# Replicating the per-token gate sums across partitions by a vector block transpose and a DRAM round trip instead of PE transposes through PSUM

A Trainium2 kernel in raw Bass, reviewed for correctness before it was run.

## The reference

~~~python
import numpy as np
import jax
import jax.numpy as jnp
def _softmax(x, axis=-1):
    return jax.nn.softmax(x, axis=axis)
def _gelu(x):
    return jax.nn.gelu(x, approximate=True)
def _silu(x):
    return jax.nn.silu(x)
def _sigmoid(x):
    return jax.nn.sigmoid(x)
def _layernorm(x, axis=-1, eps=1e-05):
    m = jnp.mean(x, axis=axis, keepdims=True)
    v = jnp.var(x, axis=axis, keepdims=True)
    return (x - m) / jnp.sqrt(v + eps)
def _scatter_add(tgt, idx, src, axis=0):
    return tgt.at[idx].add(src)
def _segment_sum(src, seg, n):
    return jax.ops.segment_sum(src, seg, n)
kernel_name = 'mk_seq_preln_d1_jaxref_r4_d938a2'
def setup_inputs(seed: int=0):
    np.random.seed(seed)
    _w = jnp.asarray
    def _L0_attn_setup():
        import jax, jax.numpy as jnp
        import numpy as np
        H = 1024
        D = H // 4
        key = jax.random.key(seed)
        k1, k2, k3, k4, k5 = jax.random.split(key, 5)
        x = jax.random.normal(k1, (4, 1024, H), dtype=jnp.float32)
        s_in = 1.0 / np.sqrt(H)
        Wqkv = jax.random.normal(k2, (H, 3 * D), dtype=jnp.float32) * s_in
        bqkv = jax.random.normal(k3, (3 * D,), dtype=jnp.float32) * 0.01
        Wo = jax.random.normal(k4, (D, H), dtype=jnp.float32) * (1.0 / np.sqrt(D))
        bo = jax.random.normal(k5, (H,), dtype=jnp.float32) * 0.01
        return {'x': x, 'Wqkv': Wqkv, 'bqkv': bqkv, 'Wo': Wo, 'bo': bo}
    _L0_attn_in = _L0_attn_setup()
    def _L0_ffn_setup():
        import jax, jax.numpy as jnp
        import numpy as np
        HID, INT, LAT, NE, K = (1024, 2048, 512, 8, 2)
        LN_EPS = 1e-05
        def _layernorm(x, gamma, beta):
            mu = jnp.mean(x, axis=-1, keepdims=True)
            var = jnp.var(x, axis=-1, keepdims=True)
            return (x - mu) * jax.lax.rsqrt(var + LN_EPS) * gamma + beta
        key = jax.random.key(seed)
        ks = jax.random.split(key, 8)
        s = lambda d: 1.0 / np.sqrt(d)
        return {'hidden_states': jax.random.normal(ks[0], (4, 512, HID), jnp.float32), 'gate_w': jax.random.normal(ks[1], (HID, NE), jnp.float32) * s(HID), 'up_w': jax.random.normal(ks[2], (HID, INT), jnp.float32) * s(HID), 'down_w': jax.random.normal(ks[3], (INT, HID), jnp.float32) * s(INT), 'fc1_w': jax.random.normal(ks[4], (HID, LAT), jnp.float32) * s(HID), 'fc2_w': jax.random.normal(ks[5], (LAT, HID), jnp.float32) * s(LAT), 'expert_w': jax.random.normal(ks[6], (LAT, LAT), jnp.float32), 'ln_gamma': jnp.ones((HID,), jnp.float32), 'ln_beta': jnp.zeros((HID,), jnp.float32)}
    _L0_ffn_in = _L0_ffn_setup()
    _d = {'L0_attn_x': _L0_attn_in['x'], 'L0_attn_Wqkv': _L0_attn_in['Wqkv'], 'L0_attn_bqkv': _L0_attn_in['bqkv'], 'L0_attn_Wo': _L0_attn_in['Wo'], 'L0_attn_bo': _L0_attn_in['bo'], 'L0_ffn_gate_w': _L0_ffn_in['gate_w'], 'L0_ffn_up_w': _L0_ffn_in['up_w'], 'L0_ffn_down_w': _L0_ffn_in['down_w'], 'L0_ffn_fc1_w': _L0_ffn_in['fc1_w'], 'L0_ffn_fc2_w': _L0_ffn_in['fc2_w'], 'L0_ffn_expert_w': _L0_ffn_in['expert_w'], 'L0_ffn_ln_gamma': _L0_ffn_in['ln_gamma'], 'L0_ffn_ln_beta': _L0_ffn_in['ln_beta']}
    _x0 = _d['L0_attn_x']
    _d['L0_attn_x'] = jax.random.normal(jax.random.fold_in(jax.random.key(seed), 1), (2, 2048, 1024), dtype=_x0.dtype)
    del _x0
    return _d
def reference(L0_attn_x, L0_attn_Wqkv, L0_attn_bqkv, L0_attn_Wo, L0_attn_bo, L0_ffn_gate_w, L0_ffn_up_w, L0_ffn_down_w, L0_ffn_fc1_w, L0_ffn_fc2_w, L0_ffn_expert_w, L0_ffn_ln_gamma, L0_ffn_ln_beta):
    def _L0_attn_ref(x, Wqkv, bqkv, Wo, bo):
        import jax, jax.numpy as jnp
        import numpy as np
        H = 1024
        D = H // 4
        B, S, C = x.shape
        d = C // 4
        qkv = jnp.einsum('bsc,cf->bsf', x, Wqkv) + bqkv
        qkv = qkv.reshape(B, S, 3, d)
        q, k, v = (qkv[:, :, 0], qkv[:, :, 1], qkv[:, :, 2])
        scale = 1.0 / jnp.sqrt(jnp.float32(d)).astype(x.dtype)
        attn = jnp.einsum('bqd,bkd->bqk', q, k) * scale
        attn = jax.nn.softmax(attn, axis=-1)
        out = jnp.einsum('bqk,bkd->bqd', attn, v)
        return jnp.einsum('bqd,dc->bqc', out, Wo) + bo
    def _L0_ffn_ref(hidden_states, gate_w, up_w, down_w, fc1_w, fc2_w, expert_w, ln_gamma, ln_beta):
        import jax, jax.numpy as jnp
        import numpy as np
        HID, INT, LAT, NE, K = (1024, 2048, 512, 8, 2)
        LN_EPS = 1e-05
        def _layernorm(x, gamma, beta):
            mu = jnp.mean(x, axis=-1, keepdims=True)
            var = jnp.var(x, axis=-1, keepdims=True)
            return (x - mu) * jax.lax.rsqrt(var + LN_EPS) * gamma + beta
        logits = jnp.einsum('bsh,he->bse', hidden_states, gate_w)
        routing_weights, selected_experts = jax.lax.top_k(logits, K)
        h = jax.nn.relu(jnp.einsum('bsh,hi->bsi', hidden_states, up_w)) ** 2
        shared_out = jnp.einsum('bsi,ih->bsh', h, down_w)
        x_latent = jnp.einsum('bsh,hl->bsl', hidden_states, fc1_w)
        expert_out = jnp.einsum('bsl,lm->bsm', x_latent, expert_w)
        moe_out = expert_out * jnp.sum(routing_weights, axis=-1, keepdims=True)
        routed_out = jnp.einsum('bsl,lh->bsh', moe_out, fc2_w)
        return _layernorm(shared_out + routed_out, ln_gamma, ln_beta)
    x = L0_attn_x
    x = x + _L0_attn_ref(_layernorm(x, axis=-1), L0_attn_Wqkv, L0_attn_bqkv, L0_attn_Wo, L0_attn_bo)
    x = x + _L0_ffn_ref(_layernorm(x, axis=-1), L0_ffn_gate_w, L0_ffn_up_w, L0_ffn_down_w, L0_ffn_fc1_w, L0_ffn_fc2_w, L0_ffn_expert_w, L0_ffn_ln_gamma, L0_ffn_ln_beta)
    return x
_drawn_inputs = setup_inputs
def setup_inputs(seed=0):
    import zlib
    import numpy as np
    out = dict(_drawn_inputs(seed))
    spreads = {'L0_ffn_ln_gamma': (1.0, 0.2), 'L0_ffn_ln_beta': (0.0, 0.1)}
    factors = {'L0_attn_bqkv': 4.043, 'L0_attn_bo': 5.323}
    for name, (base, spread) in spreads.items():
        noise = np.random.default_rng([zlib.crc32(name.encode()), seed]).standard_normal(out[name].shape)
        drawn = base * np.exp(spread * noise) if base else spread * noise
        out[name] = jnp.asarray(drawn.astype(out[name].dtype))
    for name, factor in factors.items():
        out[name] = (out[name] * factor).astype(out[name].dtype)
    return out
~~~

## The kernel before

This version passed the check below.

Parts that the change does not touch are left out, as marked.

~~~python
from contextlib import ExitStack
import numpy as np
import concourse.bass as bass
from concourse import mybir
from concourse.alu_op_type import AluOpType as ALU
F32 = mybir.dt.float32
F32R = mybir.dt.float32r
AF = mybir.ActivationFunctionType
AX = mybir.AxisListType.X
EPS = 1e-5
KB = 1024
BASE = 1152
class Queue:
    def __init__(self, sem):
        self.sem, self.count, self.ops, self.known = sem, 0, [], {}
    def wait(self, *toks):
        for sem, val in toks:
            if self.known.get(sem.name, 0) < val:
                self.known[sem.name] = val
                self.ops.append(lambda e, s=sem, v=val: e.wait_ge(s, v))
    def put(self, fn, *toks, sig=True):
        self.wait(*toks)
# ... lines 23 to 34 left out
def transformer_layer(nc, x, wqk, wv, bqk, bv, wo, woT, bo, boc, gate, upfc, dn, expT, fc2, gamma, beta, out):
    ctx = ExitStack()
    sem = lambda name: ctx.enter_context(nc.semaphore(name))
    slab = ctx.enter_context(nc.sbuf_tensor("slab", [128, 229344 - BASE], mybir.dt.uint8))
    psum = ctx.enter_context(nc.psum_tensor("psum", [128, 4096], F32))
    def at(name, shape, dt, kb):
        return nc.alloc_sbuf_tensor_at(name, shape, dt, offset=BASE + int(kb * KB))
    def bank(b, n=512):
        return psum[:, 512 * b:512 * b + n]
    pe, act, dve, pool, sp = (Queue(sem(n)) for n in ("s_pe", "s_act", "s_dve", "s_pool", "s_sp"))
    slots = {}
    def slot(name):
        if name not in slots:
            slots[name] = Slot(sem("d_" + name))
        return slots[name]
    def dma(dst, src, sl, *toks, q=None):
        s = slot(sl)
        s.n += 16
        (q or sp).wait(*toks)
        (q or sp).ops.append(lambda e: e.dma_start(dst, src).then_inc(s.sem, 16))
        return (s.sem, s.n)
    def A(o, i, f, *toks, **kw):
        return act.put(lambda e: e.activation(o, i, f, **kw), *toks)
    def TT(o, a, b, op, *toks, q=None):
        return (q or dve).put(lambda e: e.tensor_tensor(o, a, b, op=op), *toks)
    def TS(o, a, s1, s2, op0, op1, *toks, q=None):
        return (q or dve).put(lambda e: e.tensor_scalar(o, a, s1, s2, op0=op0, op1=op1), *toks)
    def STT(o, a, s, b, op0, op1, *toks):
        return dve.put(lambda e: e.scalar_tensor_tensor(o, a, s, b, op0=op0, op1=op1), *toks)
    def CP(o, i, *toks):
        return dve.put(lambda e: e.tensor_copy(o, i), *toks)
    def mm(o, w, m, start, stop, *toks, sig=False, **kw):
        return pe.put(lambda e: e.matmul(o, w, m, start=start, stop=stop, **kw), *toks, sig=sig)
    def f(ap):
        return ap.bitcast(F32)
    class Plan:
        def __init__(self):
            self.at = {}
        def add(self, n, fn, *a):
            self.at.setdefault(n, []).append(lambda: fn(*a))
        def run(self, n):
            for fn in self.at.pop(n, ()):
                fn()
    qk_s = nc.dram_tensor("qk_s", (8, 4, 128, 512), F32).ap()
    v_s = nc.dram_tensor("v_s", (4096, 264), F32).ap()
    att_s = nc.dram_tensor("att_s", (4096, 1032), F32).ap()
    x1b_s = nc.dram_tensor("x1b_s", (4096, 1024), F32).ap()
    e2_s = nc.dram_tensor("e2_s", (2, 4, 128, 512), F32).ap()
    wu_s = nc.dram_tensor("wu_s", (7, 10, 128, 1024), F32).ap()
    wd_s = nc.dram_tensor("wd_s", (7, 10, 128, 1024), F32).ap()
    rep_s = nc.dram_tensor("rep_s", (3, 128, 1024), F32).ap()
    xT_s = nc.dram_tensor("xT_s", (8, 4, 128, 1024), F32).ap()
    def rows(t, tt):
        return slice(512 * t + 128 * tt, 512 * t + 128 * tt + 128)
    pos = [220 * KB + 736]
    def small(name, shape, dt=F32):
        t = nc.alloc_sbuf_tensor_at(name, shape, dt, offset=BASE + pos[0])
        pos[0] += (int(np.prod(shape[1:])) * 4 + 31) // 32 * 32
        assert BASE + pos[0] <= 229344
        return t
    idn = small("idn", [128, 128])
    bqs = small("bqs", [128, 4])
    pw = small("pw", [128, 4])
    st = small("st", [128, 4, 12])
    mvA, veA, rA, tA = (small(n, s) for n, s in (("mvA", [128, 4, 2]), ("veA", [128, 4]), ("rA", [128, 4]), ("tA", [128, 4])))
    mvZ, veZ, rZ, tZ = (small(n, s) for n, s in (("mvZ", [128, 4, 2]), ("veZ", [128, 4]), ("rZ", [128, 4]), ("tZ", [128, 4])))
    stz = small("stz", [128, 4, 12])
    m4 = small("m4", [128, 4])
    rinv = small("rinv", [128, 4])
    rsum = small("rsum", [128, 4])
    mx8 = small("mx8", [128, 8])
    lg = small("lg", [128, 8])
    s4 = small("s4", [128, 2, 4])
    GR = small("GR", [128, 8, 8])
    mv1 = small("mv1", [128, 32, 2])
    SG = small("SG", [128, 2, 8])
    GX = small("GX", [128, 8])
    ga, gc, gb = small("ga", [128, 8]), small("gc", [128, 8]), small("gb", [128, 1])
    one = small("one", [128, 1])
    def fill(t, v):
        return pool.put(lambda e: e.memset(t, v))
    def diag(t, base, n, *toks):
        return pool.put(lambda e: e.affine_select(
            out=t, in_=t, compare_op=ALU.not_equal, fill=1.0, base=base, pattern=[[-1, n]],
            channel_multiplier=1), *toks)
    t_i = fill(idn[:, :], 0.0)
    t_pw = fill(pw[:, :], -0.5)
    t_one = fill(one[:, :], 1.0)
    t_idn = diag(idn[:, :], 0, 128, t_i)
    def bn(src, dst, *toks):
        return dve.put(lambda e: e.bn_stats(dst, src), *toks)
    def aggr(mv, s, *toks):
        return dve.put(lambda e: e.bn_aggr(mv, s), *toks)
    def rstd(mv, ve, r, tm, a, b, *toks):
        V, R, T = ve[:, a:b], r[:, a:b], tm[:, a:b]
        k = TS(V, mv[:, a:b, 1], EPS, None, ALU.add, ALU.bypass, *toks, q=pool)
        k = TT(R, V, pw[:, a:b], ALU.pow, k, t_pw, q=pool)
        k = TT(T, R, R, ALU.mult, k, q=pool)
        k = TT(T, T, V, ALU.mult, k, q=pool)
        k = TS(T, T, -0.5, 1.5, ALU.mult, ALU.add, k, q=pool)
        return TT(R, R, T, ALU.mult, k, q=pool)
    ETH, ETL = (at(n, [128, 4, 512], F32R, o) for n, o in (("ETH", 0), ("ETL", 8)))
    F2H, F2L = (at(n, [128, 4, 1024], F32R, o) for n, o in (("F2H", 16), ("F2L", 32)))
    F2R = at("F2R", [128, 4, 1024], F32, 48)
    E2O = [at("E2O0", [128, 4, 512], F32, 168.5), at("E2O1", [128, 4, 512], F32, 48)]
    ETR = at("ETR", [128, 4, 512], F32, 192.5)
    WQH, WQL = (at(n, [128, 4, 8, 128], F32R, o) for n, o in (("WQH", 64), ("WQL", 80)))
    WVH, WVL = (at(n, [128, 8, 264], F32R, o) for n, o in (("WVH", 96), ("WVL", 104.25)))
    WQR = at("WQR", [128, 4, 8, 128], F32, 144.5)
    WVR = at("WVR", [128, 8, 256], F32, 160.5)
    XA = [(at(f"XA{i}h", [128, 8, 512], F32R, 112.5 + 32 * i), at(f"XA{i}l", [128, 8, 512], F32R, 128.5 + 32 * i))
          for i in range(2)]
    RAW = [at(f"RAW{i}", [128, 4, 1024], F32, 176.5 + 16 * i) for i in range(2)]
    OUT = at("OUT", [128, 3, 512], F32, 208.5)
    bvb = at("bvb", [128, 264], F32, 214.5)
    STG = at("STG", [128, 2, 512], F32, 215.75)
    STQ = at("STQ", [128, 2, 512], F32, 194.71875)
    KH, KL = (at(n, [128, 2, 2048], F32R, o) for n, o in (("KH", 0), ("KL", 16)))
    VH, VL = (at(n, [128, 16, 256], F32R, o) for n, o in (("VH", 32), ("VL", 48)))
    QA = [(at(f"Q{i}h", [128, 2, 512], F32R, 112.5 + 8 * i), at(f"Q{i}l", [128, 2, 512], F32R, 116.5 + 8 * i))
          for i in range(2)]
    SA = at("SA", [128, 10, 1024], F32, 64)
    mx = at("mx", [128, 1024], F32, 176.6875)
    MB = at("MB", [128, 512], F32, 180.6875)
# ... lines 159 to 181 left out
    ld_g = dma(GR[:, :, :], gate, "gr")
    t_bv0 = dve.put(lambda e: e.memset(bvb[:, 256:264], 0.0))
    ld_bv = dma(bvb[:, 0:256], bv.rearrange("(a n) -> a n", a=1).to_broadcast([128, 256]), "bv")
    ld_wq = [dma(WQR[:, i], wqk[i], f"wq{i}") for i in range(4)]
    ld_wv = dma(WVR[:, :, :], wv, "wv")
# ... lines 187 to 233 left out
    def e2_evac(nh, a, on_act):
        b0 = 4 * nh + 2 * a
        dst, src = E2O[nh][:, 2 * a:2 * a + 2, :], psum[:, 512 * b0:512 * b0 + 1024].rearrange("p (a n) -> p a n", a=2)
        toks = (t_e2[nh, 2 * a + 1],) + ((f_sp[3, 1],) if nh else ())
        t = A(dst, src, AF.Copy, *toks) if on_act else CP(dst, src, *toks)
        ev_e2[nh, a] = t
        for lt in (2 * a, 2 * a + 1):
# ... lines 241 to 245 left out
    def xt_tr(u, a):
# ... lines 247 to 252 left out
        for c in range(2):
            k = 2 * a + c
            for tt in range(4):
                o = bank(xt_bank(u, a) + c)[:, 128 * tt:128 * tt + 128]
                i = RAW[u % 2][:, tt, 128 * k:128 * k + 128]
                xt_pe[u, a] = pe.put(lambda e, o=o, i=i: e.transpose(o, i, idn[:, :]), nrm1[u, tt], t_idn, *prev,
                                  sig=(c == 1 and tt == 3))
    def xt_evac(u, a, *free):
# ... lines 261 to 267 left out
    for n in range(20):
        o = bank(7)[:, 128 * (n % 4):128 * (n % 4) + 128]
        pe.put(lambda e, o=o: e.transpose(o, idn[:, :], idn[:, :]), t_idn, sig=False)
    e_split(0)
    f_split(0, 0)
# ... lines 273 to 343 left out
    def st_qk_f(t, i):
        s = out_at[t, i]
        st_qk[t, i] = dma(qk_s[t, i], outs[s], f"out{s}", ev_qk[t, i], q=act)
        out_tok[s] = (st_qk[t, i],)
    def v_bank(t, tt):
# ... lines 349 to 367 left out
    def st_v_f(t, tt):
        s = out_at[t, 4 + tt]
        st_v[t, tt] = dma(v_s[512 * t + 128 * tt:512 * t + 128 * tt + 128], outs[s][:, 0:264], f"out{s}", ev_v[t, tt], q=act)
        out_tok[s] = (st_v[t, tt],)
    kv_sp = {}
# ... lines 373 to 403 left out
    def pe_S(i, k, first=None, cs=(0, 1)):
        h, lo = QA[i % 2]
        b = i // 4
        for c in cs:
# ... lines 408 to 411 left out
            if 8 * i + k >= 2:
                toks.append(S_ev[divmod(8 * i + k - 2, 8)])
            if i > 0 and k == 1:
                toks.append(MB_t[i - 1])
# ... lines 416 to 433 left out
    def m_fold(i):
        mxf[i] = TT(mx[:, 0:512], mx[:, 0:512], mx[:, 512:1024], ALU.max, mx_t[i, 7])
    m4_t = {}
    def m_tr(i):
        for j in range(4):
            o, s = bank(2)[:, 128 * j:128 * j + 128], mx[:, 128 * j:128 * j + 128]
            t = pe.put(lambda e, o=o, s=s: e.transpose(o, s, idn[:, :]), mxf[i], S_ev[i, 7], t_idn, sig=(j == 3))
        m4_t[i] = dve.put(lambda e: e.tensor_reduce(m4[:, :], bank(2).rearrange("p (a b) -> p a b", b=128), axis=AX, op=ALU.max), t)
    def m_bc(i, *free):
        for j in range(4):
            o, s = bank(3)[:, 128 * j:128 * j + 128], m4[:, j:j + 1].to_broadcast([128, 128])
            t = pe.put(lambda e, o=o, s=s: e.transpose(o, s, idn[:, :]), m4_t[i], sig=(j == 3))
        MB_t[i] = A(MB[:, :], bank(3), AF.Copy, t, *free)
    sub_t, exp_t, ph_t, pl_t, acc_t, pv_t = {}, {}, {}, {}, {}, {}
    def P_sub(i, k):
        s = SA[:, sa(i, k), :].rearrange("p (c n) -> p c n", c=2)
        mb = MB[:, :].rearrange("p (o n) -> p o n", o=1).to_broadcast([128, 2, 512])
        sub_t[i, k] = TT(s, s, mb, ALU.subtract, MB_t[i], S_ev[i, k])
    def P_exp(i, k):
        s = SA[:, sa(i, k), :]
        exp_t[i, k] = A(s, s, AF.Exp, sub_t[i, k], scale=1.0 / 16.0)
    U_AT = {1: 0, 2: 1, 4: 2, 5: 3, 6: 4, 7: 5, 3: 6}
    D_AT = {1: 0, 2: 1, 3: 2, 5: 3, 6: 4, 7: 5, 4: 6}
    quad_st = {}
    def quad_tasks(kind, j, R, H, E, name, wd, hf, *free):
# ... lines 459 to 496 left out
        def low1():
            r = lambda ap: ap.bitcast(F32R)
            if up:
                k = TT(r(flat(E[:, 0, :])), tile(0, 0), flat(f(H[:, 0, :])), ALU.subtract, s["h"], *free)
# ... lines 501 to 504 left out
        def low2():
            r = lambda ap: ap.bitcast(F32R)
            if up:
                s["l"] = TT(r(R[:, 4:8, :]), R[:, 4:8, :], f(H[:, 3:7, :]), ALU.subtract)
            else:
                s["l"] = TT(r(R[:, 5:8, :]), R[:, 5:8, :], f(H[:, 4:7, :]), ALU.subtract)
        def store_h():
            s["a"] = dma(hs, f(H[:, :, :]), f"{name}h", s["h"], q=act)
        def store_l():
            if up:
                for i, src in ((0, E[:, 0:1, :]), (1, R[:, 0:2, :]), (3, R[:, 4:8, :])):
                    b = dma(ls[:, i:i + src.shape[1], :], src, f"{name}r", s["l"], q=act)
            else:
                b = dma(ls, R[:, 1:8, :], f"{name}r", s["l"], q=act)
            quad_st[kind, j, hf] = quad_st[name] = (s["a"], b)
        return [load, sums, high, store_h, low1, low2, store_l]
    QB = [(at(f"QR{i}a", [128, 8, 512], F32, o), at(f"QH{i}a", [128, 7, 512], F32R, o + 16), at(f"QE{i}a", [128, 1, 512], F32, o + 30))
          for i, o in enumerate((0, 32))]
    QD, QE = ((at(f"QR{n}", [128, 8, 256], F32, o), at(f"QH{n}", [128, 7, 256], F32R, o + 8), None)
              for n, o in (("d", 176.5), ("e", 128.5)))
    QF = (at("QRf", [128, 8, 256], F32, 188.25), at("QHf", [128, 7, 256], F32R, 196.25), None)
    QC = (at("QRc", [128, 8, 256], F32, 204.71875), at("QHc", [128, 7, 256], F32R, 212.71875), None)
# ... lines 527 to 584 left out
    for g in range(96):
        t, n = divmod(g, 12)
        if g == 92:
            for k in range(8):
# ... lines 589 to 608 left out
    PP = [(at(f"PH{i}", [128, 2, 512], F32R, o), at(f"PL{i}", [128, 2, 512], F32R, o + 4)) for i, o in enumerate((128.5, 136.5, 104))]
    WOH, WOL = (at(n, [128, 2, 1032], F32R, o) for n, o in (("WOH", 144.5), ("WOL", 152.5625)))
    WOR = at("WOR", [128, 2, 1024], F32, 160.625)
    WOT = at("WOT", [128, 8, 256], F32, 168.625)
    OH, OL = (at(n, [128, 2, 512], F32R, o) for n, o in (("OH", 160.625), ("OL", 164.625)))
    ATT = at("ATT", [128, 2, 1032], F32, 168.625)
    acc = at("acc", [128, 1024], F32, 182.6875)
    QR = at("QR", [128, 2, 512], F32, 186.6875)
    KVR = at("KVR", [128, 2, 512], F32, 190.6875)
    LA = at("LA", [128, 1032], F32, 190.6875)
    BO = at("BO", [128, 1024], F32, 194.71875)
    LX = at("LX", [128, 1024], F32, 198.71875)
    gred, boc_s = at("gred", [128, 2, 8], F32, 200.71875), at("boc_s", [128, 8], F32, 200.875)
    GW, WGS = at("GW", [128, 8, 8], F32, 198.71875), at("WGS", [8, 256], F32, 199.71875)
    T2 = at("T2", [128, 4, 8, 4, 32], F32, 204.71875)
    stg = {"n": 0, "free": {n: (xt_pe[7, 3], *quad_st["qd"]) for n in range(2)}, "bufs": [KVR[:, 0, :], KVR[:, 1, :]], "pre": "kvr"}
    ld_bo = [dma(BO[:, :], bo.rearrange("(a n) -> a n", a=1).to_broadcast([128, 1024]), "bo", q_sp[1])]
    ld_wo = dma(WOR[:, :, :], wo, "wo", t_A)
    wo_sp = {}
# ... lines 628 to 632 left out
    def gate_sums():
        ge = GR[:, :, :].rearrange("p k e -> p e k")
        bc = boc_s[:, :].rearrange("p (k o) -> p k o", o=1).to_broadcast([128, 8, 8])
        a = TT(GW[:, :, :], GR[:, :, :], bc, ALU.mult, ld_g, ld_boc, xt_pe[7, 3])
        dve.put(lambda e: e.tensor_reduce(gred[:, 0, :], ge, axis=AX, op=ALU.add))
        wg["a"] = dve.put(lambda e: e.tensor_reduce(gred[:, 1, :], GW[:, :, :].rearrange("p k e -> p e k"), axis=AX, op=ALU.add), a)
    def gate_sums2():
        k = mm(bank(7, 16), one[:, :].to_broadcast([128, 128]), gred[:, :, :].rearrange("p a e -> p (a e)"), True, True,
               wg["a"], t_one, ev_v[7, 3], sig=True)
        wg["sg"] = CP(SG[:, :, :].rearrange("p a e -> p (a e)"), bank(7, 16), k)
    def wo_gate1():
        for k in range(8):
            t = mm(bank(6)[0:8, 0:256], GR[:, k, :], WOT[:, k, :], k == 0, k == 7, ld_g, ld_wot, ev_v[7, 2], sig=(k == 7))
        wg[0] = A(WGS[:, :], bank(6)[0:8, 0:256], AF.Copy, t, xt_pe[7, 3])
    def wo_gate2():
        for d in range(2):
            o, i = bank(6)[:, 256 + 8 * d:264 + 8 * d], WGS[:, 128 * d:128 * d + 128]
            t = pe.put(lambda e, o=o, i=i: e.transpose(o, i, idn[0:8, 0:8]), wg[0], sig=(d == 1))
        src = bank(6)[:, 256:272].rearrange("p (d e) -> p d e", d=2)
        wo_sp[1] = wg[1] = split(WOH[:, :, 1024:1032], WOL[:, :, 1024:1032], src, t)
# ... lines 653 to 696 left out
    oh_t = {}
    rs_t, o_t, rinv_t, accf, wo_pe, att_ev, att_st = {}, {}, {}, {}, {}, {}, {}
    def acc_fold(i):
        accf[i] = TT(acc[:, 0:512], acc[:, 0:512], acc[:, 512:1024], ALU.add, acc_t[i, 7])
    def row_sums(i):
        for tt in range(4):
# ... lines 703 to 707 left out
            o, a = bank(7)[:, 128 * tt:128 * tt + 128], acc[:, 128 * tt:128 * tt + 128]
            rs_t[i] = pe.put(lambda e, o=o, a=a: e.transpose(o, a, idn[:, :]), *toks, sig=(tt == 3))
    def row_inv(i):
        k = dve.put(lambda e: e.tensor_reduce(rsum[:, :], bank(7).rearrange("p (a b) -> p a b", b=128), axis=AX, op=ALU.add), rs_t[i])
        rinv_t[i] = dve.put(lambda e: e.reciprocal(rinv[:, :], rsum[:, :]), k, *((att_ev[i - 1, 11],) if i else ()))
    def o_evac_h(i):
        src = psum[:, 2048:3072].rearrange("p (d n) -> p d n", d=2)
# ... lines 715 to 721 left out
    def wo_part(g):
        tt, c = divmod(g, 3)
        return bank(wo_bank(g), 344), slice(128 * tt, 128 * tt + 128), slice(344 * c, 344 * c + 344)
    def pe_wo1(i, g):
# ... lines 726 to 743 left out
    def ev_wo(i, g):
        tt, c = divmod(g, 3)
        n = 4 * i + tt
        toks = [wo_pe[i, g], rinv_t[i]]
        if n >= 2:
            toks.append(att_st[(n - 2) // 4, (n - 2) % 4])
        att_ev[i, g] = A(ATT[:, n % 2, 344 * c:344 * c + 344], bank(wo_bank(g), 344), AF.Copy, *toks, scale=rinv[:, tt:tt + 1])
        if c == 2:
            r = 512 * i + 128 * tt
            att_st[i, tt] = dma(att_s[r:r + 128, :], ATT[:, n % 2, :], f"att{n % 2}", att_ev[i, g], q=act)
    ln2_tr, x1b_st, xt_st = {}, {}, {}
    gl_t, gm_t, s4_t, gb_pe = {}, {}, {}, {}
    def ln2_tasks(t, tt, LX, LA, BO, T2, bet, p, lx_free=(), la_free=(), t2_free=()):
        s = {}
        def load():
            s["x"] = dma(LX[:, :], x[rows(t, tt)], f"lx{LX.name}", *((ln2_tr[p],) if p else ()), *lx_free)
            s["a"] = dma(LA[:, :], att_s[rows(t, tt)], f"la{LX.name}", *(att_st[t, q] for q in range(4)),
                         *((x1b_st[p], gl_t[p]) if p else ()), *la_free)
        def gload():
# ... lines 763 to 777 left out
        def gate():
            k = TS(ga[:, :], GX[:, :], mv1[:, 4 * t + tt, 1:2], None, ALU.mult, ALU.bypass, s["g"], q=pool)
            k = TT(ga[:, :], ga[:, :], LA[:, 1024:1032], ALU.add, k, s["a"], q=pool)
            k2 = TT(gb[:, :], mv1[:, 4 * t + tt, 0:1], mvA[:, tt, 0:1], ALU.subtract, s["r"], q=pool)
            k2 = TS(gc[:, :], SG[:, 0, :], gb[:, :], None, ALU.mult, ALU.bypass, k2, wg["sg"], q=pool)
            k = TT(ga[:, :], ga[:, :], gc[:, :], ALU.add, k, k2, q=pool)
            k = TT(ga[:, :], ga[:, :], SG[:, 1, :], ALU.add, k, q=pool)
# ... lines 785 to 788 left out
        def top2():
            k = dve.put(lambda e: e.max(mx8[:, :], lg[:, :]), gl_t[t, tt])
            gm_t[4 * t + tt] = k
            s4_t[t] = TT(s4[:, t % 2, tt:tt + 1], mx8[:, 0:1], mx8[:, 1:2], ALU.add, k, *((gb_pe[t - 2],) if t >= 2 else ()))
        def addb():
            if bet is None:
# ... lines 795 to 797 left out
        def store():
            x1b_st[t, tt] = dma(x1b_s[rows(t, tt)], LA[:, 0:1024], f"la{LX.name}", s["w"], q=act)
        def norm():
            s["n"] = TS(LX[:, :], LX[:, :], mvA[:, tt, 0:1], rA[:, tt:tt + 1], ALU.subtract, ALU.mult, s["r"])
        def trans():
            ln2_tr[t, tt] = dve.put(lambda e: e.transpose(
                T2[:, :, :, tt, :].rearrange("p m k r -> p k m r"), LX[:, :].rearrange("p (k m c) -> p k m c", k=8, m=4)), s["n"], *(t2_free() if callable(t2_free) else t2_free),
                *((xt_st[t - 1],) if t else ()))
# ... lines 806 to 824 left out
    XS = [(at(f"XS{i}h", [128, 4, 512], F32R, 16 * i), at(f"XS{i}l", [128, 4, 512], F32R, 16 * i + 8),
           at(f"XS{i}r", [128, 4, 512], F32, 16 * i + 8)) for i in range(4)]
    RG = [[(at(f"RG{i}{h}h", [128, 2, 512], F32R, 16 * i + 8 * h), at(f"RG{i}{h}l", [128, 2, 512], F32R, 16 * i + 8 * h + 4),
            at(f"RG{i}{h}r", [128, 2, 512], F32, 16 * i + 8 * h + 4)) for h in range(2)] for i in range(4)]
    HB = [at(f"HB{i}", [128, 5, 2, 512], F32, o) for i, o in enumerate((64, 88, 128, 148))]
    WR = [at(f"WR{n}", [128, 2, 512], F32R, o) for n, o in enumerate((112, 116, 120, 124, 84, 108))]
    XT = [at(f"XT{i}", [128, 4, 8, 4, 32], F32, 16 * i) for i in range(4)]
    M_LX, M_LA, BETA, GAMMA = (at(n, [128, w], F32, o) for n, w, o in (
        ("M_LX", 1024, 168), ("M_LA", 1032, 172), ("BETA", 1024, 180.0625), ("GAMMA", 1024, 184.0625)))
    XL = [(at(f"XLX{i}", [128, 1024], F32, 16 * i), at(f"XLA{i}", [128, 1032], F32, 16 * i + 4),
           at(f"XBO{i}", [128, 1024], F32, 16 * i + 8.0625)) for i in range(4)]
    SB = at("SB", [128, 2, 512], F32, 176.0625)
    RES = [at(f"RES{i}", [128, 2, 512], F32, o) for i, o in enumerate((168, 172, 0, 4, 8, 12, 16, 20))]
    ZR = [at("ZR0", [128, 2, 4, 512], F32, 188.125), at("ZR1", [128, 2, 4, 512], F32, 204.125)]
# ... lines 839 to 856 left out
    XD = at("XD", [128, 2, 4096], F32, 0)
# ... lines 858 to 893 left out
    SEQ_U = [[(p, j) for p in ps for j in range(10)] for ps in ((1, 2, 3, 6, 7, 4, 5), *3 * ((1, 2, 6, 7, 4, 5, 3),))]
    def up_end(s):
        return up_pe[s, SEQ_U[s][69][0], 9]
    PRODS = [(1, 2, 6, 7, 4, 5, 3)] * 3 + [(1, 2, 6, 5, 3, 7, 4)]
    SEQ_D = [[(p, kt) for p in PRODS[s] for kt in range(10)] for s in range(4)]
# ... lines 899 to 902 left out
    def w_load(c):
        s, n = divmod(c, 140)
        if n < 70:
            p, j = SEQ_U[s][n]
# ... lines 907 to 953 left out
    def rep_load(n, v):
        rep_ld[n] = dma(LX[:, :], v.rearrange("(a n) -> a n", a=1).to_broadcast([128, 1024]), "rl", wg[1], wg["a"], xt_pe[7, 3],
                        *rep_st.values())
    def rep_store(n, t, tok):
# ... lines 958 to 962 left out
    BETA_A = at("BETA_A", [128, 1024], F32, 186.6875)
# ... lines 964 to 1046 left out
    XNAME = {1: "B11", 2: "B21", 3: "B22", 4: "T4", 5: "T1", 6: "T2", 7: "T3"}
    bank_free = {}
    p1_t, q_t, v_t, u4_t, p3_t = {}, {}, {}, {}, {}
    hA, hB, hC, hD, s1_t, s2_t, s4d_t = {}, {}, {}, {}, {}, {}, {}
    def u_bank(s, n):
        return n % 4 if 140 * s + n < 12 else (4 * s + n) % 8
    def d_bank(s, p):
# ... lines 1054 to 1085 left out
    def finish(s, h, c, kp, k):
        if kp < 4:
            k = A(h, h, AF.Relu, k)
            return A(h, h, AF.Square, k)
        sb = SB[:, c, :].rearrange("p (o n) -> p o n", o=1).to_broadcast([128, 2, 512])
        return TT(h, h, sb, ALU.mult, k, sb_t[2 * s + c])
    def u_evac(s, p, kp, b):
        A_, B_, C_, D_ = (q[:, kp] for q in quarters(s))
# ... lines 1094 to 1110 left out
        elif p == 5:
# ... lines 1112 to 1114 left out
            if s == 0:
                hB[s, kp] = finish(s, B_, 1, kp, t)
        else:
            t = TT(B_, B_, src, ALU.add, k, u4_t[s, kp])
            hB[s, kp] = finish(s, B_, 1, kp, t)
        bank_free[b] = bank_free[b + 1] = (t,)
    def u_chunk(s, n):
        c = 140 * s + n
        p, j = SEQ_U[s][n]
        b = u_bank(s, n)
        w, x = WR[w_slot(c)], xs_slot(s, XNAME[p])
        o = bank(b)
# ... lines 1127 to 1136 left out
    def h_sum12(s, kp):
        A_, B_, C_, D_ = quarters(s)
        s1_t[s, kp] = TT(B_[:, kp], B_[:, kp], C_[:, kp], ALU.add, hB[s, kp], hC[s, kp])
        s2_t[s, kp] = TT(A_[:, kp], B_[:, kp], A_[:, kp], ALU.subtract, s1_t[s, kp], op_t[s, 1, kp])
    def h_sum4(s, kp):
        A_, B_, C_, D_ = quarters(s)
# ... lines 1143 to 1145 left out
    def h_op(s, m):
        p, kp = PRODS[s][m // 5], m % 5
        A_, B_, C_, D_ = quarters(s)
# ... lines 1149 to 1161 left out
    def z_evac(s, p, ts_, b, k):
        ZA, ZB, ZD, ZC = (ZR[r][:, c, ts_, :] for r in range(2) for c in range(2))
# ... lines 1164 to 1218 left out
            dn_pe[s, p, kt] = k
            w_free[w_slot(c)] = (k,)
        return k
    def d_chunk(s, n):
        p, kt = SEQ_D[s][n]
        for tt in range(4):
            k = d_tile(s, n, tt, tt == 3 or (kt == 9 and tt == 1))
            if kt == 9 and tt % 2:
                z_evac(s, p, slice(tt - 1, tt + 1), d_bank(s, p), k)
    bz, res_ld, res_free, ag_t, fin = {}, {}, {}, {}, {}
    def z_stat(s, r, tt, c):
        bz[s, r, tt, c] = bn(ZR[r][:, c, tt, :], stz[:, tt, 6 * c:6 * c + 6], z_t[s, (("A", "B"), ("D", "C"))[r][c], tt])
    def z_fin(s, r, a, b):
        for tt in range(a, b):
            k = ag_t[s, r, tt] = aggr(mvZ[:, tt, :], stz[:, tt, :], bz[s, r, tt, 0], bz[s, r, tt, 1])
        k = rstd(mvZ, veZ, rZ, tZ, a, b, k)
        for tt in range(a, b):
            fin[s, r, tt] = k
    def parts(s, r, g):
        for i in range(4):
            n = 512 * (2 * s + r) + 128 * i + 32 * g
            yield slice(32 * i, 32 * i + 32), slice(n, n + 32)
    def res_at(s, r, tt):
        return 4 * r + tt if s == 3 else tt % 2
    def res_load(s, r, tt, *toks):
        i = res_at(s, r, tt)
        for ps, rs in parts(s, r, tt):
            res_ld[s, r, tt] = dma(RES[i][ps].rearrange("p a n -> p (a n)"), x1b_s[rs], f"res{i}",
                                   *(x1b_st[2 * s + r, q] for q in range(4)), *res_free.get(i, ()), *toks)
    gam = GAMMA[:, :].rearrange("p (a n) -> p a n", a=2)
    def z_out(s, r, tt):
        z = ZR[r][:, :, tt, :]
        k = STT(z, z, mvZ[:, tt, 0:1], gam, ALU.subtract, ALU.mult, ag_t[s, r, tt], ld_gamma)
        k = STT(z, z, rZ[:, tt:tt + 1], RES[res_at(s, r, tt)][:, :, :], ALU.mult, ALU.add, k, fin[s, r, tt], res_ld[s, r, tt])
        fin[s, r, tt] = k
        res_free[res_at(s, r, tt)] = (k,)
    def z_store(s, r, tt):
        for ps, rs in parts(s, r, tt):
            t = dma(out[rs].rearrange("p (a n) -> p a n", a=2), ZR[r][ps, :, tt, :], f"zo{r}{tt}", fin[s, r, tt], q=act)
        z_free[r, tt] = (t,)
    sb_t = {}
    def gate_bc(tg, b):
        for tt in range(4):
            o, v = bank(b)[:, 128 * tt:128 * tt + 128], s4[:, tg % 2, tt:tt + 1].to_broadcast([128, 128])
            k = pe.put(lambda e, o=o, v=v: e.transpose(o, v, idn[:, :]), s4_t[tg], *bank_free[b], sig=(tt == 3))
        gb_pe[tg] = k
        s = tg // 2
        free = (hB[s - 1, 4],) if s else (att_st[7, 2], att_st[7, 3], m4_t[7])
        sb_t[tg] = A(SB[:, tg % 2, :].rearrange("p (g t r) -> p g t r", g=4, t=4),
                     bank(b).rearrange("p (t g r) -> p g t r", t=4, g=4), AF.Copy, k, *free)
        bank_free[b] = (sb_t[tg],)
    def bo_load(s):
        ld_bo.append(dma(XL[(1 + s) % 4][2][:, :], rep_s[2], "bo", up_pe[s, 5 if s else 4, 9], rep_st[2]))
    plan = ffn_plan
    def chunk(c):
        s, n = divmod(c, 140)
        w_fill(c)
        if n < 70:
            u_chunk(s, n)
        else:
            d_chunk(s, n - 70)
        plan.run(c)
    LN2_U0 = ((0, 0, 1, 1, 2, 2, 2, 3, 3, 3, 3, 3), (0, 0, 1, 1, 1, 2, 2, 2, 3, 3, 3, 3),
              (0, 0, 1, 1, 1, 1, 1, 1, 2, 2, 2, 2, 2, 3, 4, 5))
    LN2_D = (0, 2, 3, 3, 4, 4, 4, 5, 6, 6, 7, 8, 9, 10, 11, 12)
    for s in range(4):
        u, d = 140 * s, 140 * s + 70
        if s:
            for n, (name, h) in enumerate((q, h) for q in ("T1", "T2", "T4", "T3") for h in range(2)):
                plan.add(u + 2 + n, x_sum, s, name, h)
            for h in range(2):
                plan.add(u + 9 + h, x_piece, s, "T2", h)
                plan.add(u + 11 + h, x_piece, s, "T3", h)
            for tt in range(4):
                plan.add(u - 3 + tt // 2, z_stat, s - 1, 0, tt, 0)
                plan.add(u, z_stat, s - 1, 0, tt, 1)
            plan.add(u + 1, z_fin, s - 1, 0, 0, 4)
            for tt in range(4):
                plan.add(u + (0, 3, 7, 10)[tt], res_load, s - 1, 0, tt)
                plan.add(u + 4 + 3 * tt, z_out, s - 1, 0, tt)
                plan.add(u + 7 + 3 * tt, z_store, s - 1, 0, tt)
        else:
            plan.add(-1, w_fill, -1)
            for tt in range(1, 4):
                def run(tt=tt, c=(0, 4, 7)[tt - 1]):
                    lx, la, p = (*XL[3][:2], None) if tt == 3 else (LX, LA, (1, tt - 1))
                    free = dict(lx_free=(pv_t[7, 7],), la_free=(pv_t[7, 7],)) if tt == 3 else {}
                    ln2_at(plan, c, LN2_U0[tt - 1], 1, tt, lx, la, BO, T2, (BETA_A, ld_beta_a), p, **free)
                plan.add((0, 4, 7)[tt - 1], run)
            for h in range(2):
                plan.add(2 + h, x_piece, 0, "B21", h)
            for m in range(7):
                def run(m=m, c=11 + 7 * m):
                    buf, name = ((QF, "qf"), (QC, "qc"))[m % 2]
                    free = quad_st[name] if m > 1 else (xt_st[1],) if m else (ln2_tr[1, 3], x1b_st[1, 2], gl_t[1, 3])
                    tasks = quad_tasks("d", (18 - 7 + m) // 2 + 1, *buf, name, 256, (18 - 7 + m) % 2, *free)
                    tasks[0]()
                    for n, task in zip((2, 3, 3, 4, 4, 5), tasks[1:]):
                        plan.add(c + n, task)
                plan.add(11 + 7 * m, run)
            for n, (name, h) in enumerate((q, h) for q in ("T1", "T2", "T4", "T3") for h in range(2)):
                plan.add((15, 16, 18, 21)[n // 2], x_sum, s, name, h)
            for h in range(2):
                plan.add(14 + h, x_piece, s, "B22", h)
                plan.add(18 + h, x_piece, s, "T1", h)
                plan.add(20 + h, x_piece, s, "T4", h)
                plan.add(22 + h, x_piece, s, "T2", h)
                plan.add(30 + h, x_piece, s, "T3", h)
        for h in range(2):
            if s:
                plan.add(u + 18 + h, x_piece, s, "T4", h)
                plan.add(u + 24 + h, x_piece, s, "T1", h)
                plan.add(u + 30 + h, x_piece, s, "B22", h)
        plan.add(u + 16, gate_bc, 2 * s, u_bank(s, 20))
        plan.add(u + 28, gate_bc, 2 * s + 1, u_bank(s, 32))
        for m in range(35):
            plan.add(d + 2 * m - 7 + (2 if s == 0 and 2 <= m < 4 else 0), h_op, s, m)
        for kp in range(5):
            plan.add(d + 4 + 2 * kp, h_sum12, s, kp)
            plan.add(d + 17 + 2 * kp, h_sum4, s, kp)
        if s < 3:
            plan.add(u + 61, bo_load, s)
            for q in range(8):
                def run(s=s, q=q, d=d):
                    free = {}
                    if q == 0:
                        free = dict(lx_free=(fin[s - 1, 0, 2],) if s else (att_st[7, 2], att_st[7, 3], wo_pe[7, 11]),
                                    la_free=(fin[s - 1, 0, 3],) if s else (att_st[7, 2], att_st[7, 3]),
                                    t2_free=lambda: (up_pe[s, 3 if s else 7, 9],))
                    elif q == 1:
                        free = dict(lx_free=(up_pe[s, 5, 9],), la_free=(up_pe[s, 5, 9],))
                    lx, la = XL[(1 + s) % 4][:2] if q % 2 else (M_LX, M_LA)
                    ln2_at(plan, d - 6 + 7 * q, LN2_D, 2 * s + 2 + q // 4, q % 4, lx, la, XL[(1 + s) % 4][2], XT[(2 + s) % 4],
                           (BETA, (ld_beta,)), divmod(8 * s + 8 + q - 2, 4) if q > 1 else None, **free)
                plan.add(d - 6 + 7 * q, run)
            for r in range(2):
                plan.add(d + 40 + r, x_load, s + 1, 0, r, lambda s=s: (op_t[s, 7, 4],))
                plan.add(d + 58 + r, x_load, s + 1, 1, r, lambda s=s: (op_t[s, 4, 4],))
            for h in range(2):
                plan.add(d + 56 + h, x_piece, s + 1, "B11", h)
                plan.add(d + 60 + h, x_piece, s + 1, "B21", h)
        if s == 3:
            for tt in range(4):
                for r in range(2):
                    plan.add(d + 4 + 8 * tt + 4 * r, lambda r=r, tt=tt: res_load(3, r, tt, up_pe[3, 3, 9]))
                plan.add(d + 42 + tt, z_stat, 3, 0, tt, 0)
                plan.add(d + 50 + tt // 2, z_stat, 3, 0, tt, 1)
                plan.add(d + 52 + 2 * tt, z_out, 3, 0, tt)
                plan.add(d + 53 + 2 * tt, z_store, 3, 0, tt)
            plan.add(d + 51, z_fin, 3, 0, 0, 4)
            continue
        for tt in range(4):
            plan.add(d + 52 + tt // 2, z_stat, s, 1, tt, 0)
            plan.add(d + 59, z_stat, s, 1, tt, 1)
        plan.add(d + 60, z_fin, s, 1, 0, 4)
        for tt in range(4):
            def run(s=s, tt=tt):
                res_load(s, 1, tt, *((ln2_tr[2 * s + 3, 2], x1b_st[2 * s + 3, 2], gl_t[2 * s + 3, 2]) if tt < 2 else ()))
            plan.add(d + (54, 55, 64, 67)[tt], run)
            plan.add(d + 61 + 3 * tt, z_out, s, 1, tt)
            plan.add(d + 64 + 3 * tt, z_store, s, 1, tt)
    bank_free.update({b: (S_ev[7, 6], S_ev[7, 7], MB_t[7], m4_t[7]) for b in range(4)})
    nup = 0
    for k in range(8):
        pv_step(7, k)
        if k:
# ... lines 1385 to 1420 left out
    def tail_out2(tt, c):
        z, cs = ZR[1][:, c, tt, :], slice(512 * c, 512 * c + 512)
        k = STT(z, z, rZ[:, tt:tt + 1], RES[4 + tt][:, c, :], ALU.mult, ALU.add, mul[tt], fin[3, 1, tt], res_ld[3, 1, tt])
        for n, (ps, rs) in enumerate(parts(3, 1, tt)):
            dma(out[rs, cs], ZR[1][ps, c, tt, :], f"zo{tt}{n // 2}", k, q=(act, sp)[n // 2])
    done = {}
    for tt in range(4):
# ... lines 1428 to 1442 left out
    with nc.Block() as block:
# ... lines 1444 to 1450 left out
        def _(e):
            act.emit(e)
        @block.vector
        def _(e):
            dve.emit(e)
        @block.gpsimd
        def _(e):
            pool.emit(e)
    ctx.close()
def kernel(**inputs):
# ... lines 1461 to 1465 left out
    W = a["L0_attn_Wqkv"]
# ... lines 1467 to 1487 left out
    for name, v in ins.items():
        v = _np.ascontiguousarray(v)
        arrays[f"in_{name}_dram"] = v
        args.append(nc.dram_tensor(f"in_{name}_dram", v.shape, _mybir.dt.from_np(v.dtype), kind="ExternalInput").ap())
    args.append(nc.dram_tensor("out_0_dram", (4096, 1024), _mybir.dt.float32, kind="ExternalOutput").ap())
# ... lines 1493 to 1496 left out
~~~

## The change

The gate multiplier of each 512-token tile must stand in every partition of `SB`, with tokens in (g, t, r) order, before the latent rows of the up product are scaled. The change takes this off the tensor engine and PSUM for all tiles but the first. `gate_row` copies the four gate columns into `SB`, block-transposes them on the vector engine and stores the 16 short rows to a small DRAM tensor `sc_s`. `gate_ld` then reads those 512 values back with a partition broadcast, early enough that the later multiply does not wait.

~~~diff
--- before.py
+++ after.py
@@ -82,8 +82,9 @@
     e2_s = nc.dram_tensor("e2_s", (2, 4, 128, 512), F32).ap()
     wu_s = nc.dram_tensor("wu_s", (7, 10, 128, 1024), F32).ap()
     wd_s = nc.dram_tensor("wd_s", (7, 10, 128, 1024), F32).ap()
     rep_s = nc.dram_tensor("rep_s", (3, 128, 1024), F32).ap()
+    sc_s = nc.dram_tensor("sc_s", (8, 4, 4, 32), F32).ap()
     xT_s = nc.dram_tensor("xT_s", (8, 4, 128, 1024), F32).ap()
     def rows(t, tt):
         return slice(512 * t + 128 * tt, 512 * t + 128 * tt + 128)
     pos = [220 * KB + 736]
@@ -1266,8 +1267,18 @@
         free = (hB[s - 1, 4],) if s else (att_st[7, 2], att_st[7, 3], m4_t[7])
         sb_t[tg] = A(SB[:, tg % 2, :].rearrange("p (g t r) -> p g t r", g=4, t=4),
                      bank(b).rearrange("p (t g r) -> p g t r", t=4, g=4), AF.Copy, k, *free)
         bank_free[b] = (sb_t[tg],)
+    g_st = {}
+    def gate_row(tg):
+        s, r = divmod(tg, 2)
+        k = gb_pe[tg] = CP(SB[:, r, 0:4], s4[:, r, :], s4_t[tg], *((hB[s - 1, 4],) if s else (att_st[7, 2], att_st[7, 3], m4_t[7])))
+        k = dve.put(lambda e: e.transpose(SB[:, r, 32:64], SB[:, r, 0:32]), k)
+        for g in range(4):
+            g_st[tg] = dma(sc_s[tg, g], SB[32 * g:32 * g + 4, r, 32:64], f"gs{r}", k, q=act)
+    def gate_ld(tg):
+        sb_t[tg] = dma(SB[:, tg % 2, :], sc_s[tg].rearrange("g t r -> (g t r)").rearrange("(a n) -> a n", a=1).to_broadcast([128, 512]),
+                       f"gb{tg % 2}", g_st[tg], q=act)
     def bo_load(s):
         ld_bo.append(dma(XL[(1 + s) % 4][2][:, :], rep_s[2], "bo", up_pe[s, 5 if s else 4, 9], rep_st[2]))
     plan = ffn_plan
     def chunk(c):
@@ -1328,10 +1339,15 @@
             if s:
                 plan.add(u + 18 + h, x_piece, s, "T4", h)
                 plan.add(u + 24 + h, x_piece, s, "T1", h)
                 plan.add(u + 30 + h, x_piece, s, "B22", h)
-        plan.add(u + 16, gate_bc, 2 * s, u_bank(s, 20))
-        plan.add(u + 28, gate_bc, 2 * s + 1, u_bank(s, 32))
+        if s == 0:
+            plan.add(u + 16, gate_bc, 0, u_bank(s, 20))
+        else:
+            plan.add(u + 5, gate_row, 2 * s)
+            plan.add(u + 10, gate_ld, 2 * s)
+        plan.add(u + 34, gate_row, 2 * s + 1)
+        plan.add(u + 39, gate_ld, 2 * s + 1)
         for m in range(35):
             plan.add(d + 2 * m - 7 + (2 if s == 0 and 2 <= m < 4 else 0), h_op, s, m)
         for kp in range(5):
             plan.add(d + 4 + 2 * kp, h_sum12, s, kp)
~~~

## The check

The check is the build for the chip, then a run in the instruction-level simulator with its race detector on. The run must end, and the outputs must be finite and agree with the reference within bounds. The ways it can end:

A. it passes
B. a data race: two accesses to the same memory (SBUF, PSUM or DRAM) that nothing orders, a PSUM bank conflict among them
C. a semaphore race: a wait that different increments can meet, or an increment or clear that is not ordered with a wait and can change what the wait sees
D. deadlock or hang: instructions wait on each other for ever, whether the build finds the cycle, the simulator stops, or the run times out
E. NaN or inf turns up in an output or on the way
F. wrong values: finite, but they differ from the reference by more than the check allows
G. a read of memory that was never written or still holds another tile's data, or an access out of bounds
H. the build refuses the kernel: no space, an operand or instruction that the hardware rules do not allow, or a check of the builder such as low-precision accumulation
I. the chip stops the program with an error

## The review, before the run

**Layout.** The old path put `s4[32g+r, t]` at column (g, t, r), through the "p (t g r) -> p g t r" view of the bank. The new path copies `s4[:, r, :]` to columns 0:4 and transposes `SB[:, r, 0:32]` into `SB[:, r, 32:64]`. The Trainium skill's VectorE page says this transpose works on independent 32×32 blocks, so partition 32g+t, column 32+r' receives `s4[32g+r', t]`. Rows `SB[32*g:32*g+4, r, 32:64]` go to `sc_s[tg, g]`, both [4, 32]. Flattening "g t r" restores the same 512-value order. The path is fp32 copies only, so values are unchanged.

**Uninitialised columns.** The transpose also reads columns 4:32, which `CP` does not write.
- For tg=1, `SB` row 1 starts at 178.0625 KB, which is `mx` column 352. Columns 352:384 of `mx` were written by the last fold and are finite.
- For tg≥2 the row holds an earlier gate vector.
- The junk lands on partitions 32g+4 and up. It is never stored, and `gate_ld` overwrites it.

**Order on SB.**
- Earlier readers are the kp=4 `finish` multiplies, all on DVE. The last is `hB[s-1, 4]`: P3 ends the order for s≥1, and for s=0 P5 finishes B. `CP` waits for it.
- For tg=1 the wait is `m4_t[7]`, behind the PE transposes that read `mx`, plus the two `att_st` stores.
- The transpose waits for the copy, the four stores wait for `k`, and `gate_ld` waits for `g_st[tg]` on the same ACT queue. The load therefore cannot overtake the transpose or the stores that read the row.
- `finish` waits for `sb_t`, now a DMA token.

**Semaphore counts.** Slot `gs{r}` gets 4×16=64 per use, and the kept token is the final total, so it needs all four stores. The next use comes two tiles later, after ACT has passed that wait. `gb{r}` gets 16 per use. Its next increment follows `hB` of the previous stage, so every `finish` waiter has already passed. Row 0 and row 1 have separate slots.

**s4 reuse.** `top2` waits for `gb_pe[t-2]`, which is now the DVE copy, the only reader of `s4` for that tile. Copies run at u+5 and u+34. Overwrites begin no earlier than d-6 = u+64.

**Plan times.**
- `s4_t[2s]` and `s4_t[2s+1]` come from the previous stage, whose last task falls near d+55, before the next u. For s=0, tile 1 ends near chunk 12, before 34.
- `sb_t[2s]` is first needed at chunk 19 (P2, kp=4) and is created at u+10, or u+16 for s=0.
- `sb_t[2s+1]` is first needed by P5, at chunk 59 or later, and is created at u+39. No key is missing.

**PSUM and lost waits.** Without `gate_bc`, `bank_free[b]` keeps the token of the last evacuation, which is what the next up chunk needs. PE loses its wait on `s4_t`, and DVE loses a wait on an old PE token. In the visible code the accesses carry their own tokens, and later evacuations imply more recent PE progress.

**Deadlock.** Every token waited for was made earlier in emission order, so no cycle appears. ACT merely stalls on the round trip.

**DRAM and builder.** Each tg has its own part of `sc_s`, written before it is read. The [1, 512] to [128, 512] broadcast follows the `bo` and `bv` loads. DVE `transpose` on fp32 is already used in `trans`. Four semaphores are added, against the 256 on the core, of which some are reserved.

**Least trusted.** The tg=1 row deserves the least trust. There the transpose reads bytes last written as `mx`, and the PE and ACT orderings that the old broadcast gave for free are gone. Some omitted line could have leaned on those, though none visible does.

A 0.87, B 0.04, C 0.01, D 0.01, E 0.01, F 0.02, G 0.02, H 0.02, I 0.00.

Forecast: A.

## The result

The version read memory that it had not written, or went out of bounds.

~~~text
RuntimeError: Attempt to read data for sbuf tensor SB_215 (id: 173) accessed memory that's potentially conflicting with
  - mx_109 (line 41, 
~~~

## The repair

A later version passed the same check. Against the failing version:

~~~diff
--- before.py
+++ after.py
@@ -1265,19 +1265,19 @@
         gb_pe[tg] = k
         s = tg // 2
         free = (hB[s - 1, 4],) if s else (att_st[7, 2], att_st[7, 3], m4_t[7])
         sb_t[tg] = A(SB[:, tg % 2, :].rearrange("p (g t r) -> p g t r", g=4, t=4),
                      bank(b).rearrange("p (t g r) -> p g t r", t=4, g=4), AF.Copy, k, *free)
         bank_free[b] = (sb_t[tg],)
     g_st = {}
     def gate_row(tg):
         s, r = divmod(tg, 2)
-        k = gb_pe[tg] = CP(SB[:, r, 0:4], s4[:, r, :], s4_t[tg], *((hB[s - 1, 4],) if s else (att_st[7, 2], att_st[7, 3], m4_t[7])))
+        k = gb_pe[tg] = CP(SB[:, r, 0:4], s4[:, r, :], s4_t[tg], hB[s - 1, 4])
         k = dve.put(lambda e: e.transpose(SB[:, r, 32:64], SB[:, r, 0:32]), k)
         for g in range(4):
             g_st[tg] = dma(sc_s[tg, g], SB[32 * g:32 * g + 4, r, 32:64], f"gs{r}", k, q=act)
     def gate_ld(tg):
         sb_t[tg] = dma(SB[:, tg % 2, :], sc_s[tg].rearrange("g t r -> (g t r)").rearrange("(a n) -> a n", a=1).to_broadcast([128, 512]),
                        f"gb{tg % 2}", g_st[tg], q=act)
     def bo_load(s):
         ld_bo.append(dma(XL[(1 + s) % 4][2][:, :], rep_s[2], "bo", up_pe[s, 5 if s else 4, 9], rep_st[2]))
     plan = ffn_plan
@@ -1336,23 +1336,23 @@
                 plan.add(22 + h, x_piece, s, "T2", h)
                 plan.add(30 + h, x_piece, s, "T3", h)
         for h in range(2):
             if s:
                 plan.add(u + 18 + h, x_piece, s, "T4", h)
                 plan.add(u + 24 + h, x_piece, s, "T1", h)
                 plan.add(u + 30 + h, x_piece, s, "B22", h)
         if s == 0:
             plan.add(u + 16, gate_bc, 0, u_bank(s, 20))
-        else:
-            plan.add(u + 5, gate_row, 2 * s)
-            plan.add(u + 10, gate_ld, 2 * s)
-        plan.add(u + 34, gate_row, 2 * s + 1)
-        plan.add(u + 39, gate_ld, 2 * s + 1)
+            plan.add(u + 28, gate_bc, 1, u_bank(s, 32))
+        else:
+            for c in range(2):
+                plan.add(u + (5, 34)[c], gate_row, 2 * s + c)
+                plan.add(u + (10, 39)[c], gate_ld, 2 * s + c)
         for m in range(35):
             plan.add(d + 2 * m - 7 + (2 if s == 0 and 2 <= m < 4 else 0), h_op, s, m)
         for kp in range(5):
             plan.add(d + 4 + 2 * kp, h_sum12, s, kp)
             plan.add(d + 17 + 2 * kp, h_sum4, s, kp)
         if s < 3:
             plan.add(u + 61, bo_load, s)
             for q in range(8):
                 def run(s=s, q=q, d=d):
~~~

## Which parts matter

Each of these was run through the same check:

- only the part of the repair at lines 1345 to 1349 (from `else:`) of the failing version: passed the check

## Why

**The fault.** It is in the first use of `gate_row` on row 1 of `SB`, that is tile 1, scheduled by `plan.add(u + 34, gate_row, 2 * s + 1)` with `s == 0`. The function writes four columns, `CP(SB[:, r, 0:4], s4[:, r, :], ...)`, and then reads thirty-two, `e.transpose(SB[:, r, 32:64], SB[:, r, 0:32])`. In the printed code, columns 4:32 have no writer through `SB` before that read.

**Whose bytes they are.** `SB` is placed at 176.0625 KB and one of its rows is 512 fp32, or 2 KB, so row 1 starts at 178.0625 KB. `mx` is placed at 176.6875 KB and is 4 KB wide. The distance is 1.375 KB, or 1408 bytes, or 352 fp32 columns. `SB[:, 1, 0:32]` therefore lies on `mx` columns 352:384. The copy takes over 352:356, and 356:384 still hold what `mx` was last given, by the `m_fold` of tile 7 into `mx[:, 0:512]`. The transpose reads them under the name `SB`, and the simulator stops with "Attempt to read data for sbuf tensor SB_215" in conflict with "mx_109".

**Why only tile 1.**
- Tile 0 is still made by `gate_bc`, which writes all 512 columns of row 0.
- Tiles 2, 4 and 6 transpose row 0 after that write. Tiles 3, 5 and 7 would find row 1 filled by the 512-column load of `gate_ld`.
- The other reads are covered. The stores read columns 32:64, which the transpose writes in every partition. The `finish` multiply reads a row that `gate_bc` or `gate_ld` has filled.

**What the repair does.** It gives tile 1 back to `plan.add(u + 28, gate_bc, 1, u_bank(s, 32))` and keeps `gate_row` for `s >= 1`. `gate_bc` evacuates a whole PSUM bank into `SB[:, 1, :]`, so all 512 columns belong to `SB` before tile 3 transposes the row. This is a cure: no transpose reads a column that lacks an earlier write through `SB`. Columns 4:32 still carry leftovers of an older gate vector, but those are `SB`'s own data and are never stored.

The run of parts decides. The lines from `else:` in the schedule passed the check alone.

The other edit drops the conditional wait list inside `gate_row` in favour of `hB[s - 1, 4]`. It has nothing to do with the fault. Once `gate_row` is called only for `s >= 1`, the old expression yields the same token. The remaining `for c in range(2)` loop is only a rewriting of the four `plan.add` lines.

Keeping tile 1 on the new path should also work if `SB[:, 1, 0:32]` is filled on the vector queue before the copy, under the same waits, and the copy waits for that fill; not run.

**Not settled.** The message is cut off after the first tensor, so it does not show whether others were listed. It does not name the instruction either. The tile follows from the code and from the run of parts.

## On a chip

By the code it would probably do no harm on a chip. The transpose only moves the stale `mx` values to partitions 32g+4 and up, the stores read only partitions 32g to 32g+3, and `gate_ld` overwrites the row before the multiply. This rests on the code and on the 32×32 block rule of the Trainium skill's VectorE page; no chip run is shown.

## The review in hindsight

The review stood on the exact spot and passed over it. It wrote "The transpose also reads columns 4:32, which `CP` does not write", placed row 1 at `mx` column 352, and closed the point with "were written by the last fold and are finite". It assumed that only the value of the leftover bytes and their destination could matter.

The value argument is sound, but it answers E and F. For G the question is who owns the bytes at the read. The code settles that before any run: `SB` and `mx` are separate allocations at overlapping offsets, and no printed line that runs before `gate_row(1)` writes `SB[:, 1, 4:32]`. That is a read of another tensor's data by definition, whether or not the result is used.

The closing paragraph even named the tg=1 row as least trusted, yet the forecast gave G 0.02. The layout check, the reasoning for tg≥2, the `s4` reuse and the plan times agree with the repaired version, which keeps that path for tiles 2 to 7 and passes.

## What to carry to other kernels

When a full-width write is replaced by a narrow one followed by an operation on a fixed block, such as a 32×32 transpose, list every column the block reads and find its writer in the same tensor. In a hand-placed layout, do this for the first use of each buffer row, since later uses may be covered by earlier full writes, and again for any use after an overlapping tensor has written those bytes. That leftover bytes are finite and their results discarded does not close the point: where another tensor wrote them last, the simulator can refuse the read itself.
